# A change to a kernel

A Trainium2 kernel in raw Bass. Each change is traced through the code before it is run; then its result is given, and at the end why.

## The inputs

The reference program's inputs, by name, type and shape:

~~~text
x: float32 [4, 512, 512]
ctx_1024: float32 [4, 512, 256]
L0_attn_w_q: float32 [512, 512]
L0_attn_w_k: float32 [512, 512]
L0_attn_w_v: float32 [512, 512]
L0_attn_w_o: float32 [512, 512]
L0_xattn_in_proj_w: float32 [512, 256]
L0_xattn_conv_w: float32 [512, 4]
L0_xattn_conv_b: float32 [512]
L0_xattn_x_proj_w: float32 [48, 512]
L0_xattn_dt_proj_w: float32 [512, 16]
L0_xattn_dt_proj_b: float32 [512]
L0_xattn_A_log: float32 [512, 16]
L0_xattn_D: float32 [512]
L0_ffn_router_w: float32 [8, 512]
L0_ffn_w_gate: float32 [8, 352, 512]
L0_ffn_w_up: float32 [8, 352, 512]
L0_ffn_w_down: float32 [8, 512, 352]
~~~

## The kernel

This version passes the check below. Parts that the changes do not touch are left out, as marked.

~~~python
from contextlib import ExitStack
import concourse.bass as bass
from concourse import mybir
P = 128
NB, S, E = 4, 512, 512
KT = E // P
TOK = NB * S
TT = TOK // P
TB = S // P
HD, HG = 32, 4
NG = 4
NST = 16
DCX, KC = 256, 2
DC = 4
DR = 16
NBC = 2 * NST
XR = 3 * NBC + DR
TURNS = NB * NG
NE, FI = 8, 352
FK = 3
FL = FI - 2 * P
TILES = (2 * TOK) // P + NE
EPS = 1e-5
ROUND = 1.5 * 2.0**23
KB = 1024
FRONT_DVE, JOIN_DVE = 37, 29
ALU = mybir.AluOpType
ACT = mybir.ActivationFunctionType
AX = mybir.AxisListType.X
# ... lines 30 to 32 left out
U32 = mybir.dt.uint32
MAX_STEP = [[m for m in range(16) if 2 + m // 4 == n] for n in range(NST)]
AT_STEP = [[i for i in range(16) if 7 + i * 9 // 16 == n] for n in range(NST)]
HEAD_STEP = [9, 11, 13, NST]
NDA, NBS, NH, NHC, NPT = 4, 3, 3, 3, 3
class Chain:
    def __init__(self, eng, sem):
        self.eng, self.sem, self.done, self.at, self.n, self.per = eng, sem, 0, 0, 0, None
    def turn(self, i, per):
        self.at, self.n, self.per = i * per + self.done, 0, per
    def ended(self, turns):
        assert self.n == self.per, (self.n, self.per)
        self.done, self.n, self.per = self.done + turns * self.per, 0, None
        self.at = self.done
    def mark(self, ins):
        ins.then_inc(self.sem, 1)
        self.n += 1
        if self.per is None:
            self.done, self.at, self.n = self.done + 1, self.done + 1, 0
        return self.at + self.n
    def link(self, ins):
        self.eng.wait_ge(self.sem, self.mark(ins))
def apart(eng, steps):
    eng.sem_inc(steps, 1)
def decoder_layer(nc, x, ctx_t, w_attn_t, in_w_t, ssm_par, xp_t, dt_w_t, router_t, wg_t, wu_t, wd_t,
                  k_square, k_sel, k_shift, k_route, out):
    x_tok = x.rearrange("b (t p) c -> b p t c", p=P)
    with ExitStack() as ctx:
        base = (nc.sbuf_base + 63) // 64 * 64
        def at(name, offset, shape, dt):
            return nc.alloc_sbuf_tensor_at(name, shape, dt, offset=base + int(offset))
        def psum(name, shape, dt):
            return ctx.enter_context(nc.psum_tensor(name, shape, dt))
        def sem(name):
            return ctx.enter_context(nc.semaphore(name))
        o = 0
        def take(name, shape, dt, size):
            nonlocal o
            t = at(name, o, shape, dt)
            o += size
            return t
        delta = take("delta", [P, 2, S], F32, 4 * KB)
        du = take("du", [P, 2, S], F32, 4 * KB)
        dA = take("dA", [P, NDA, S], F32, NDA * 2 * KB)
        dBu = take("dBu", [P, NDA, S], F32, NDA * 2 * KB)
        Bs = take("Bs", [P, NBS, S], F32, NBS * 2 * KB)
        hC = take("hC", [P, NHC, S], F32, NHC * 2 * KB)
        qf = take("qf", [P, S], F32, 2 * KB)
        kf = take("kf", [P, S], F32, 2 * KB)
        vf = take("vf", [P, TB, HG, HD + 1], F32, 2112)
        pT = take("pT", [P, NPT, S], F32, NPT * 2 * KB)
        sp_ab = take("sp_ab", [P, S], F32, 2 * KB)
        sp_ex = take("sp_ex", [P, S], F32, 2 * KB)
        sp_u1 = take("sp_u1", [P, S], F32, 2 * KB)
        sp_ln = take("sp_ln", [P, S], F32, 2 * KB)
        sp_r = take("sp_r", [P, S], F32, 2 * KB)
        sp_one = take("sp_one", [P, 1], F32, 32)
        dt_wc = take("dt_wc", [XR, P], F32, 512)
        mT = take("mT", [P, S], BF16, KB)
        xqT = take("xqT", [P, KT, TOK], BF16, 16 * KB)
        scale_row = take("scale_row", [P, TOK], F32, 8 * KB)
        assert o <= 88 * KB, o
        f_junk = at("f_junk", 0, [P, KT, E], F32)
        f_xc = at("f_xc", 8 * KB, [P, TB, E], F32)
        f_xm = at("f_xm", 16 * KB, [P, TB, E], F32)
# ... lines 98 to 105 left out
        bcs = at("bcs", 120 * KB, [3 * NBC, TOK], BF16)
        dt_w = at("dt_w", 124 * KB, [XR, E], F32)
        in_w = at("in_w", 126 * KB, [P, KC, E], F32)
        h = at("h", 126 * KB, [P, NH, S], F32)
        xp_w = at("xp_w", 130 * KB, [P, NG, XR], F32)
        Du = at("Du", 134 * KB, [P, S], F32)
        zeros = at("zeros", 132 * KB, [P, E], F32)
        j_z = at("j_z", 120 * KB, [P, TB, E], F32)
        j_x = at("j_x", 128 * KB, [P, TB, E], F32)
        wT = at("wT", 136 * KB, [P, 4, KT, E], BF16)
# ... lines 116 to 121 left out
        identF = take("identF", [P, P], F32, 512)
# ... lines 123 to 125 left out
        triB = take("triB", [P, P], BF16, 256)
        onesF = take("onesF", [P, P], F32, 512)
        onesB = take("onesB", [P, P], BF16, 256)
        sel = take("sel", [3 * NBC, NBC, P], BF16, 8 * KB)
        shift = take("shift", [P, HG, P], BF16, KB)
        par = take("par", [P, NG, DC + 3 + NST], F32, 384)
        negA = take("negA", [P, NG, NST], F32, 256)
# ... lines 133 to 201 left out
        ps_misc, ps_sc, ps_o, ps_y, ps_C, ps_B = bank[0], bank[1:3], bank[3], bank[4], bank[5:7], bank[7]
        slots_x = nc.dram_tensor("slots_x", (TILES * P, E), F32, kind="Internal").ap()
        slots_y = nc.dram_tensor("slots_y", (TILES * P, E), F32, kind="Internal").ap()
        d_const, d_ssm, d_ctx = sem("d_const"), sem("d_ssm"), sem("d_ctx")
        d_w = [sem(f"d_w{i}") for i in range(4)]
        d_x = [sem(f"d_x{i}") for i in range(NB)]
        d_zero, d_route = sem("d_zero"), sem("d_route")
        consts, zeroed = sem("consts"), sem("zeroed")
        wabs_done, wsum_done, wt_done = sem("wabs_done"), sem("wsum_done"), sem("wt_done")
        negA_done = sem("negA_done")
        dve_steps, act_steps, pe_steps = sem("dve_steps"), sem("act_steps"), sem("pe_steps")
# ... lines 213 to 216 left out
            sem, ("f_in", "f_inev", "f_conv", "f_silu", "f_xd", "f_xdev", "f_split"))
        dt_ps, dt_abs, dt_exp, dt_u1, dt_ln, dt_relu, dt_done, du_done = map(
            sem, ("dt_ps", "dt_abs", "dt_exp", "dt_u1", "dt_ln", "dt_relu", "dt_done", "du_done"))
        dA_done, B_ps, B_ev, dBu_done, scan_done, C_ps, hC_done, y_acc, y_ps, y_ev, Du_done = map(
            sem, ("dA_done", "B_ps", "B_ev", "dBu_done", "scan_done", "C_ps", "hC_done", "y_acc",
                  "y_ps", "y_ev", "Du_done"))
        q_ps, q_ev, k_ps, k_ev, v_ps, v_ev, s_ps, max_done, mhl_done, mT_ps, mT_ev = map(
            sem, ("q_ps", "q_ev", "k_ps", "k_ev", "v_ps", "v_ev", "s_ps", "max_done", "mhl_done",
                  "mT_ps", "mT_ev"))
        st_ps, exp_done, pv_done, o_ev, dtw_ev = map(sem, ("st_ps", "exp_done", "pv_done", "o_ev", "dtw_ev"))
        main_done = sem("main_done")
        d_jx, j_used, j_quant, j_tr, j_trev, j_proj, j_x1, j_stats, j_rstd, j_silu, j_zt, j_gate, j_x2 = map(
            sem, ("d_jx", "j_used", "j_quant", "j_tr", "j_trev", "j_proj", "j_x1", "j_stats", "j_rstd",
                  "j_silu", "j_zt", "j_gate", "j_x2"))
        j_stats2, j_rstd2, j_nm2, j_norm, j_nt, j_ntev, j_lg, j_lgev = map(
            sem, ("j_stats2", "j_rstd2", "j_nm2", "j_norm", "j_nt", "j_ntev", "j_lg", "j_lgev"))
# ... lines 233 to 238 left out
        e_tr, e_trev, e_g, e_silu, e_act, e_at, e_atev, e_d, e_dev = map(
            sem, ("e_tr", "e_trev", "e_g", "e_silu", "e_act", "e_at", "e_atev", "e_d", "e_dev"))
# ... lines 241 to 246 left out
        def _(sp):
            for w in range(4):
                sp.dma_start(w_stage[:, w], w_attn_t[w].rearrange("(k p) o -> p k o", p=P)).then_inc(d_w[w], 16)
            sp.dma_start(c_sq[:], k_square.rearrange("k p c -> p k c")).then_inc(d_const, 16)
            sp.dma_start(c_sel[:], k_sel).then_inc(d_const, 16)
            sp.dma_start(c_shift[:], k_shift).then_inc(d_const, 16)
            sp.dma_start(par[:], ssm_par.rearrange("(g p) c -> p g c", p=P)).then_inc(d_ssm, 16)
            sp.dma_start(in_w[:], in_w_t.rearrange("(k p) o -> p k o", p=P)).then_inc(d_ssm, 16)
            sp.dma_start(dt_w[:], dt_w_t).then_inc(d_ssm, 16)
            sp.dma_start(xp_w[:], xp_t.rearrange("(g p) c -> p g c", p=P)).then_inc(d_ssm, 16)
            sp.dma_start(rw[:], router_t.rearrange("(k p) e -> p k e", p=P)).then_inc(d_const, 16)
            for b in range(NB):
                sp.dma_start(xa[:, b * TB:(b + 1) * TB], x_tok[b]).then_inc(d_x[b], 16)
            sp.dma_start(f_ctx[:], ctx_t.rearrange("b (k p) l -> p (b k) l", p=P).rearrange(
                "p (b k) l -> p b k l", k=KC)).then_inc(d_ctx, 16)
            sp.wait_ge(zeroed, 1)
            sp.dma_start(slots_x.rearrange("(t p) c -> p t c", p=P),
                         zeros[:, None, :].broadcast_to([P, TILES, E])).then_inc(d_zero, 16)
            sp.wait_ge(main_done, 4)
            with sp.Fori(0, NB) as b:
                sp.wait_ge(j_used, b + 1)
                sp.dma_start(j_x[:], x_tok[b]).then_inc(d_jx, 16)
            sp.dma_start(wg[:], wg_t.rearrange("e (k p) i -> p (e k) i", p=P).rearrange(
                "p (e k) i -> p e k i", k=KT)).then_inc(d_wg, 16)
            sp.dma_start(wu[:], wu_t.rearrange("e (k p) i -> p (e k) i", p=P).rearrange(
                "p (e k) i -> p e k i", k=KT)).then_inc(d_wu, 16)
            sp.wait_ge(j_lgev, NB + 1)
            sp.dma_start(c_route[:], k_route).then_inc(d_route, 16)
            for c in range(2):
                sp.dma_start(wd[:, :, c], wd_t[:, c * P:(c + 1) * P, :].rearrange("e p o -> p e o")).then_inc(d_wd, 16)
            sp.dma_start(wd[0:FL, :, 2], wd_t[:, 2 * P:FI, :].rearrange("e p o -> p e o")).then_inc(d_wd, 16)
            for c in range(4):
                sp.wait_ge(sc_done[c], 8 * TT)
            slots_xt = slots_x.rearrange("(t p) c -> t p c", p=P)
            with sp.Fori(0, TILES // 2) as i:
                for c in range(2):
                    sp.wait_ge(e_tr, i * 2 + c + 1)
                    sp.dma_start(e_x[:, c], slots_xt[i * 2 + c]).then_inc(d_ex[c], 16)
            for c in range(4):
                sp.wait_ge(d_out[c], 16 * (TT // 4))
        @block.gpsimd
        def _(pool):
            own = Chain(pool, pool_own)
            nc.gpsimd.memset(zeros[:], 0.0).then_inc(zeroed, 1)
            nc.gpsimd.memset(onesF[:], 1.0).then_inc(consts, 1)
            nc.gpsimd.memset(onesB[:], 1.0).then_inc(consts, 1)
            own.link(nc.gpsimd.memset(halfs[:], -0.5))
            pool.sem_inc(dBu_done, NBS)
            with pool.Fori(0, NB) as b:
                pool.wait_ge(f_stats, b + 1)
                nc.gpsimd.tensor_tensor(rstd[:], vare[:], halfs[:], ALU.pow).then_inc(f_rstd, 1)
            def softplus_end(nx, par_, i):
                pool.wait_ge(dt_u1, i)
                own.link(nc.gpsimd.tensor_tensor(sp_ab[:], sp_u1[:], sp_one[:, 0:1].broadcast_to([P, S]), ALU.subtract))
                own.link(nc.gpsimd.tensor_tensor(sp_ex[:], sp_ex[:], sp_ab[:], ALU.subtract))
                pool.wait_ge(dt_relu, i)
                own.link(nc.gpsimd.tensor_tensor(sp_ab[:], sp_ex[:], sp_r[:], ALU.add))
                pool.wait_ge(dt_ln, i)
                own.link(nc.gpsimd.tensor_tensor(delta[:, par_], sp_ab[:], sp_ln[:], ALU.add))
                pool.sem_inc(dt_done, 1)
                nc.gpsimd.tensor_tensor(du[:, par_], delta[:, par_], uy[:, nx], ALU.mult).then_inc(du_done, 1)
            pool.wait_ge(f_split, NB)
            own.link(nc.gpsimd.memset(sp_one[:], 1.0))
            softplus_end(0, 0, 1)
            with pool.Fori(0, TURNS // 2) as pair:
              own.turn(pair, 8)
              for c in range(2):
                it = pair * 2 + c
                pool.wait_ge(du_done, it + 1)
                for n in range(NST):
                    pool.wait_ge(B_ev, it * NST + n + 2)
                    pool.wait_ge(scan_done, it * NST + n + 1)
                    nc.gpsimd.tensor_tensor(dBu[:, n % NDA], du[:, c], Bs[:, n % NBS],
                                            ALU.mult).then_inc(dBu_done, 1)
                    if n == 10:
                        softplus_end((it + 1) % TURNS, 1 - c, it + 2)
            own.ended(TURNS // 2)
            pool.wait_ge(du_done, TURNS + 1)
            pool.sem_inc(main_done, 1)
            with pool.Fori(0, NB) as b:
                pool.wait_ge(j_stats, b + 1)
                nc.gpsimd.tensor_tensor(rstd[:], vare[:], halfs[:], ALU.pow).then_inc(j_rstd, 1)
                pool.wait_ge(j_stats2, b + 1)
                nc.gpsimd.tensor_tensor(rs2[:, bass.ts(b, TB)], vare[:], halfs[:], ALU.pow).then_inc(j_rstd2, 1)
            pool.wait_ge(r_slots, 1)
            pool.wait_ge(d_zero, 16)
            for t in range(TT):
                pool.wait_ge(r_norm, t + 1)
                for j in range(2):
                    pool.indirect_dma_start(
                        out=slots_x, out_offset=bass.IndirectOffsetOnAxis(ap=slot[:, j, t:t + 1], axis=0),
                        in_=j_n4[:, t % 4], in_offset=None).then_inc(sc_done[t % 4], 16)
            for c in range(2):
                pool.wait_ge(d_ey[c], 16 * (TILES // 2) + 16)
            for t in range(TT):
                if t >= 4:
                    pool.wait_ge(o_done, t - 3)
                for j in range(2):
                    pool.indirect_dma_start(
                        out=o_r[:, t % 4, j], out_offset=None, in_=slots_y,
                        in_offset=bass.IndirectOffsetOnAxis(ap=slot[:, j, t:t + 1], axis=0)).then_inc(g_row[t % 4], 16)
        @block.scalar
        def _(act):
# ... lines 350 to 361 left out
            with act.Fori(0, NB) as b:
# ... lines 363 to 376 left out
                for g in range(NG):
                    act.wait_ge(f_conv, b * NG + g + 1)
                    nc.scalar.activation(uy[:, b * NG + g], f_cv[:, g % 2], ACT.Silu).then_inc(f_silu, 1)
                act.wait_ge(f_xd, b + 1)
                nc.scalar.activation(xd[:, bass.ts(b, S)], bank[5][0:XR, :], ACT.Copy).then_inc(f_xdev, 1)
            dtb = DC + 1
            def softplus_mid(g, i):
                act.wait_ge(dt_relu, i)
                nc.scalar.activation(sp_ab[:], ps_misc[:], ACT.Abs, bias=par[:, g, dtb:dtb + 1]).then_inc(dt_abs, 1)
                act.wait_ge(dt_abs, i)
                nc.scalar.activation(sp_ex[:], sp_ab[:], ACT.Exp, scale=-1.0).then_inc(dt_exp, 1)
                act.wait_ge(dt_exp, i)
                nc.scalar.activation(sp_u1[:], sp_ex[:], ACT.Copy, bias=1.0).then_inc(dt_u1, 1)
                act.wait_ge(dt_u1, i)
                nc.scalar.activation(sp_ln[:], sp_u1[:], ACT.Ln).then_inc(dt_ln, 1)
            act.wait_ge(f_split, NB)
            softplus_mid(0, 1)
            act.wait_ge(vf_ones, 1)
            with act.Fori(0, TURNS) as it:
                b, g = it // NG, it % NG
                act.wait_ge(dt_done, it + 1)
                for n in range(NST):
                    act.wait_ge(scan_done, it * NST + n + 1)
                    nc.scalar.activation(dA[:, n % NDA], delta[:, it % 2], ACT.Exp,
                                         scale=negA[:, g, n:n + 1]).then_inc(dA_done, 1)
                    act.wait_ge(B_ps, it * NST + n + 1)
                    act.wait_ge(dBu_done, it * NST + n + 1)
                    nc.scalar.activation(Bs[:, n % NBS], ps_B[:], ACT.Copy).then_inc(B_ev, 1)
                    if n == 0:
                        act.wait_ge(y_ps, it + 1)
                        nc.scalar.activation(Du[:], uy[:, it], ACT.Identity,
                                             scale=par[:, g, DC + 2:DC + 3]).then_inc(Du_done, 1)
                    if n == 3:
                        act.wait_ge(v_ps, it + 1)
# ... lines 411 to 415 left out
                    if n == 5:
                        nc.scalar.activation(dt_wc[:], dt_w[:, bass.ds((it + 1) % NG * P, P)], ACT.Copy).then_inc(dtw_ev, 1)
                    if n == 7:
                        act.wait_ge(mT_ps, it + 1)
                        nc.scalar.activation(mT[0:2 * HG], ps_misc.bitcast(BF16)[0:2 * HG, 0:S], ACT.Copy).then_inc(mT_ev, 1)
                    if n == 9:
                        softplus_mid((it + 1) % NG, it + 2)
                    for i in AT_STEP[n]:
                        hh, kt = i // TB, i % TB
                        w = S - kt * P
                        act.wait_ge(st_ps, it * 16 + i + 1)
                        act.wait_ge(pv_done, it * 16 + i + 1)
                        nc.scalar.activation(pT[:, i % NPT, 0:w], ps_sc[i % 2][:, 0:w], ACT.Exp).then_inc(exp_done, 1)
                act.wait_ge(y_ps, it + 2)
                apart(act, act_steps)
                nc.scalar.activation(uy[:, it], ps_y[:], ACT.Copy).then_inc(y_ev, 1)
            act.wait_ge(y_ev, TURNS + 1)
            act.sem_inc(main_done, 1)
            with act.Fori(0, NB) as b:
# ... lines 435 to 445 left out
                def norm_back(t):
                    act.wait_ge(j_nt, b * TB + t + 3)
                    nc.scalar.activation(j_nT[:, t % 2], bank[5 + t % 2][:], ACT.Copy).then_inc(j_ntev, 1)
# ... lines 449 to 465 left out
            def transposed(j, c):
                act.wait_ge(e_tr, j + 3)
                act.wait_ge(e_g, j + 1)
                nc.scalar.activation(e_xT[:, c], bank[0][:], ACT.Copy).then_inc(e_trev, 1)
            def silu(j, c):
                act.wait_ge(e_g, j + 3)
                act.wait_ge(e_act, j + 1)
                nc.scalar.activation(e_s[:, c], bank[1 + c][:, 0:FI], ACT.Silu).then_inc(e_silu, 1)
            def store(j, c):
                act.wait_ge(e_dev, j + 3)
                act.dma_start(slots_yt[j], e_y[:, c]).then_inc(d_ey[c], 16)
# ... lines 477 to 491 left out
        @block.tensor
        def _(pe):
            mm = nc.tensor.matmul
            for free, count in ((y_acc, NHC), (y_ps, 1), (pv_done, NPT), (j_zt, 1), (j_nt, 2), (e_tr, 2),
                                (e_g, 2), (e_at, 2), (e_d, 2)):
                pe.sem_inc(free, count)
            pe.wait_ge(consts, 3)
            pe.wait_ge(wabs_done, 4)
            mm(bank[6][:, 0:4], onesF[:], wstat[:, 0, :], start=True, stop=True).then_inc(wsum_done, 1)
            pe.wait_ge(d_ssm, 64)
            pe.wait_ge(d_ctx, 16)
# ... lines 503 to 525 left out
            pe.wait_ge(wt_done, 4)
            pe.wait_ge(vf_ones, 1)
            mm(ps_misc[:], dt_w[:, 0:P], xd[:, 0:S], start=True, stop=True).then_inc(dt_ps, 1)
            with pe.Fori(0, TURNS) as it:
                b, g = it // NG, it % NG
                def accumulate(n):
                    pe.wait_ge(hC_done, it * NST + n + 3)
                    if n == 0:
                        pe.wait_ge(y_ev, it + 1)
                    for t in range(TB):
                        last = mm(ps_y[:, t * P:(t + 1) * P], hC[:, n % NHC, t * P:(t + 1) * P], identF[:],
                                  start=n == 0 and t == 0, stop=False, is_transpose=True, skip_group_check=True)
                    last.then_inc(y_acc, 1)
                def scores(m):
                    hh, qt = m // TB, m % TB
                    if m == 0:
                        pe.wait_ge(exp_done, it * 16 + 1)
                        pe.wait_ge(k_ev, it + 1)
                    if m >= 2:
                        pe.wait_ge(max_done, it * 16 + m - 1)
                    w = (qt + 1) * P
                    r = slice(hh * HD, (hh + 1) * HD)
                    mm(ps_sc[m % 2][:, 0:w], qf[r, qt * P:(qt + 1) * P], kf[r, 0:w],
                       start=True, stop=False, skip_group_check=True)
                    mm(ps_sc[m % 2][:, w - P:w], identB[:], maskQ[:], start=False, stop=True,
                       skip_group_check=True).then_inc(s_ps, 1)
                def scores_t(i):
                    hh, kt = i // TB, i % TB
# ... lines 554 to 556 left out
                    if i >= 2:
                        pe.wait_ge(exp_done, it * 16 + i)
                    w = S - kt * P
                    r = slice(hh * HD, (hh + 1) * HD)
                    mm(ps_sc[i % 2][:, 0:w], kf[r, kt * P:(kt + 1) * P], qf[r, kt * P:S],
                       start=True, stop=False, skip_group_check=True)
                    mm(ps_sc[i % 2][:, 0:P], identB[:], maskK[:], start=False, stop=False, skip_group_check=True)
                    mm(ps_sc[i % 2][:, 0:w], shift[:, hh], mT[:, kt * P:S], start=False, stop=True,
                       skip_group_check=True).then_inc(st_ps, 1)
                def values(i):
                    hh, kt = i // TB, i % TB
                    pe.wait_ge(exp_done, it * 16 + i + 2)
                    if kt == 0:
                        pe.wait_ge(o_ev, it * HG + hh + 1)
                    for qt in range(kt, TB):
                        last = mm(ps_o[:, qt * (HD + 1):(qt + 1) * (HD + 1)], pT[:, i % NPT, (qt - kt) * P:(qt - kt + 1) * P],
                                  vf[:, kt, hh], start=kt == 0 and qt == 0, stop=kt == qt, skip_group_check=True)
                    last.then_inc(pv_done, 1)
                for n in range(NST):
                    pe.wait_ge(B_ev, it * NST + n + 1)
                    mm(ps_B[:], sel[:, n], bcs[:, bass.ds(b * S, S)], start=True, stop=True).then_inc(B_ps, 1)
                    pe.wait_ge(hC_done, it * NST + n + 1)
                    mm(ps_C[n % 2][:], sel[:, NST + n], bcs[:, bass.ds(b * S, S)], start=True, stop=True).then_inc(C_ps, 1)
                    if n >= 2:
                        accumulate(n - 2)
                    if n == 0:
                        pe.wait_ge(dt_abs, it + 1)
                        pe.wait_ge(dt_relu, it + 1)
                        for k in range(KT):
                            last = mm(ps_misc[:], wT[:, 0, k, bass.ds(g * P, P)], xqT[:, k, bass.ds(b * S, S)],
# ... lines 587 to 614 left out
                    if n == 7:
                        pe.wait_ge(mT_ev, it + 1)
                        pe.wait_ge(dtw_ev, it + 1)
                        mm(ps_misc[:], dt_wc[:], xd[:, bass.ds((it + 1) % TURNS // NG * S, S)],
                           start=True, stop=True).then_inc(dt_ps, 1)
                values(15)
                accumulate(14)
                accumulate(15)
                pe.wait_ge(Du_done, it + 1)
                for t in range(TB):
                    last = mm(ps_y[:, t * P:(t + 1) * P], Du[:, t * P:(t + 1) * P], identF[:],
                              start=False, stop=True, is_transpose=True, skip_group_check=True)
                last.then_inc(y_ps, 1)
            pe.wait_ge(y_ps, TURNS + 1)
            pe.sem_inc(main_done, 1)
            with pe.Fori(0, NB) as b:
                for t in range(TB):
# ... lines 632 to 650 left out
                def logits(t):
                    pe.wait_ge(j_ntev, b * TB + t + 3)
                    for k in range(KT):
                        last = mm(bank[7][:, t * NE:(t + 1) * NE], j_nT[:, t % 2, k * P:(k + 1) * P], rw[:, k],
                                  start=k == 0, stop=k == KT - 1)
                    return last
# ... lines 657 to 673 left out
            def rows_t(j, c, half):
                pe.wait_ge(d_ex[c], half * 16 + 16)
                pe.wait_ge(e_trev, j + 1)
                for k in range(KT):
                    last = nc.tensor.transpose(bank[0][:, k * P:(k + 1) * P], e_x[:, c, k * P:(k + 1) * P], identF[:])
                last.then_inc(e_tr, 1)
            def gate_up(j, c):
                pe.wait_ge(e_trev, j + 2)
                pe.wait_ge(e_act, j + 1)
                apart(pe, pe_steps)
                e = pe.value_load(tile_e[0:1, bass.ds(j, 1)], min_val=0, max_val=NE - 1)
                for k in range(KT):
                    mm(bank[1 + c][:, 0:FI], e_xT[:, c, k * P:(k + 1) * P], wg[:, e, k], start=k == 0, stop=k == KT - 1)
                for k in range(KT):
                    last = mm(bank[3 + c][:, 0:FI], e_xT[:, c, k * P:(k + 1) * P], wu[:, e, k],
                              start=k == 0, stop=k == KT - 1)
                last.then_inc(e_g, 1)
            def act_t(j, c):
                pe.wait_ge(e_act, j + 3)
                pe.wait_ge(e_atev, j + 1)
                for f in range(FK):
                    w = P if f < FK - 1 else FL
                    last = nc.tensor.transpose(bank[5][0:w, f * P:(f + 1) * P], e_a[:, c, f * P:f * P + w], identF[:])
                last.then_inc(e_at, 1)
            def down(j, c):
                pe.wait_ge(e_atev, j + 2)
                pe.wait_ge(e_dev, j + 1)
                apart(pe, pe_steps)
                e = pe.value_load(tile_e[0:1, bass.ds(j, 1)], min_val=0, max_val=NE - 1)
                for f in range(FK):
                    w = P if f < FK - 1 else FL
                    last = mm(bank[6 + c][:], e_aT[0:w, c, f], wd[0:w, e, f], start=f == 0, stop=f == FK - 1)
                last.then_inc(e_d, 1)
# ... lines 707 to 725 left out
        def _(dve):
# ... lines 727 to 729 left out
                                (j_lgev, 1), (e_act, 2), (e_atev, 1), (e_dev, 2)):
                dve.sem_inc(free, count)
            own.link(v.memset(f_xp[:, :, 0:DC - 1], 0.0))
            dve.wait_ge(d_const, 64)
            v.tensor_copy(identF[:], c_sq[:, 0])
            v.tensor_copy(identB[:], c_sq[:, 0])
            v.tensor_copy(maskQ[:], c_sq[:, 1])
# ... lines 737 to 751 left out
            with dve.Fori(0, NB) as b:
# ... lines 753 to 797 left out
                apart(dve, dve_steps)
                v.tensor_copy(bcs[2 * NBC:, cols], f_r1[2 * NBC:3 * NBC]).then_inc(f_split, 1)
            own.ended(NB)
            def relu(g, i):
                dve.wait_ge(dt_ps, i)
                v.tensor_scalar(sp_r[:], ps_misc[:], par[:, g, DC + 1:DC + 2], 0.0, ALU.add, ALU.max).then_inc(dt_relu, 1)
            dve.wait_ge(f_split, NB)
            v.memset(mT[:], 0.0)
            v.memset(vf[:, :, :, HD:], 1.0).then_inc(vf_ones, 1)
            relu(0, 1)
            with dve.Fori(0, TURNS) as it:
                own.turn(it, 1 + HG)
                b, g = it // NG, it % NG
                def times_C(n):
                    dve.wait_ge(scan_done, it * NST + n + 1 + NDA)
                    dve.wait_ge(C_ps, it * NST + n + 1)
                    dve.wait_ge(y_acc, it * NST + n + 1)
                    v.tensor_tensor(hC[:, n % NHC], h[:, n % NH], ps_C[n % 2][:], ALU.mult).then_inc(hC_done, 1)
                def head_out(hh):
                    dve.wait_ge(pv_done, it * 16 + (hh + 1) * TB + NPT)
                    po = ps_o[:, 0:TB * (HD + 1)].rearrange("p (t d) -> p t d", d=HD + 1)
                    own.link(v.reciprocal(rden[:], po[:, :, HD]))
                    v.tensor_tensor(xa[:, bass.ts(b, TB), bass.ds(g * P + hh * HD, HD)], po[:, :, 0:HD],
                                    rden[:, :, None].broadcast_to([P, TB, HD]), ALU.mult).then_inc(o_ev, 1)
                for n in range(NST):
                    dve.wait_ge(hC_done, it * NST + n + 2 - NH + 1)
                    dve.wait_ge(dA_done, it * NST + n + 1)
                    dve.wait_ge(dBu_done, it * NST + n + 1 + NBS)
                    v.tensor_tensor_scan(h[:, n % NH], dA[:, n % NDA], dBu[:, n % NDA], 0.0,
                                         ALU.mult, ALU.add).then_inc(scan_done, 1)
                    if n >= 1:
                        times_C(n - 1)
                    if n == 0:
                        dve.wait_ge(q_ps, it + 1)
                        v.scalar_tensor_tensor(out=qf[:], in0=ps_misc[:], scalar=cqk[:, 0:1],
                                               in1=scale_row[:, bass.ts(b, S)], op0=ALU.mult, op1=ALU.mult).then_inc(q_ev, 1)
                    if n == 1:
                        dve.wait_ge(k_ps, it + 1)
                        v.tensor_tensor(kf[:], ps_misc[:], scale_row[:, bass.ts(b, S)], ALU.mult).then_inc(k_ev, 1)
                    for m in MAX_STEP[n]:
                        hh, qt = m // TB, m % TB
                        dve.wait_ge(s_ps, it * 16 + m + 1)
                        v.tensor_reduce(mx[:, qt, hh:hh + 1], ps_sc[m % 2][:, 0:(qt + 1) * P], AX, ALU.max).then_inc(max_done, 1)
                    if n == 5:
                        dve.wait_ge(max_done, it * 16 + 16)
                        own.link(v.tensor_copy(mhl[:, :, 0:HG], mx[:]))
                        v.tensor_tensor(mhl[:, :, HG:], mx[:], mhl[:, :, 0:HG], ALU.subtract).then_inc(mhl_done, 1)
                    if n == 8:
                        relu((it + 1) % NG, it + 2)
                    if n in HEAD_STEP:
                        head_out(HEAD_STEP.index(n))
                times_C(NST - 1)
# ... lines 850 to 853 left out
            def stats(b, done):
                apart(dve, dve_steps)
                for t in range(TB):
                    own.mark(v.bn_stats(bn6[:, t], xa[:, b * TB + t]))
                dve.wait_ge(dve_own, own.at + own.n)
                apart(dve, dve_steps)
                for t in range(TB):
                    own.mark(v.bn_aggr(mv[:, t], bn6[:, t]))
                dve.wait_ge(dve_own, own.at + own.n)
                v.tensor_scalar(vare[:], mv[:, :, 1], EPS, None, ALU.add).then_inc(done, 1)
# ... lines 864 to 900 left out
            def over_e(a):
                return a[:, :, None].broadcast_to([P, TT, NE])
# ... lines 903 to 946 left out
            def act(j, c):
                dve.wait_ge(e_silu, j + 1)
                dve.wait_ge(e_at, j + 1)
                v.tensor_tensor(e_a[:, c], e_s[:, c], bank[3 + c][:, 0:FI], ALU.mult).then_inc(e_act, 1)
            def act_back(j, c):
                dve.wait_ge(e_at, j + 3)
                dve.wait_ge(e_d, j + 1)
                v.tensor_copy(e_aT[:, c, 0:FK - 1], bank[5][:, 0:(FK - 1) * P].rearrange("p (f c) -> p f c", c=P))
                v.tensor_copy(e_aT[0:FL, c, FK - 1], bank[5][0:FL, (FK - 1) * P:FK * P]).then_inc(e_atev, 1)
            def rows_out(j, c, half):
                dve.wait_ge(e_d, j + 3)
                dve.wait_ge(d_ey[c], half * 16 + 16)
                v.tensor_copy(e_y[:, c], bank[6 + c][:]).then_inc(e_dev, 1)
# ... lines 960 to 981 left out
def kernel(x, ctx_1024, L0_attn_w_q, L0_attn_w_k, L0_attn_w_v, L0_attn_w_o, L0_xattn_in_proj_w, L0_xattn_conv_w,
# ... lines 983 to 1006 left out
    a["k_sel"] = np.tile(np.eye(NBC, dtype=f), (3, 1))
    sh = np.zeros((P, HG, P), f)
    for r in range(2 * HG):
        sh[r, r % HG] = -1
    a["k_shift"] = sh
    keep = np.ones((NE, TT), f)
    keep[:, 0] = 0
    row = np.concatenate([np.tile(np.arange(NE, dtype=f), TT), keep.ravel(), np.repeat(np.arange(TILES, dtype=f), NE)])
    a["k_route"] = np.tile(row, (P, 1))
    nc = bacc.Bacc("TRN2", target_bir_lowering=False, num_devices=1)
    arrays = {f"in_{n}": np.ascontiguousarray(v) for n, v in a.items()}
    args = {n: nc.dram_tensor(f"in_{n}", v.shape, mybir.dt.from_np(v.dtype), kind="ExternalInput").ap()
            for n, v in a.items()}
    out = nc.dram_tensor("out", (TOK, E), F32, kind="ExternalOutput").ap()
# ... lines 1021 to 1024 left out
~~~

## The check

Each version is built for the chip and then run in the instruction-level simulator with its race detector on. The run must end, and the outputs must be finite and agree with the reference within bounds. A version can fail by a data race, a semaphore race, a deadlock, NaN or inf, wrong values, a read of memory that it has not written, or a refusal by the build. The simulator fills memory that was never written with NaN and refuses most reads of bytes that still belong to an earlier tile.

## Change 1, to the kernel above

~~~diff
--- before.py
+++ after.py
@@ -33,8 +33,9 @@
 U32 = mybir.dt.uint32
 MAX_STEP = [[m for m in range(16) if 2 + m // 4 == n] for n in range(NST)]
 AT_STEP = [[i for i in range(16) if 7 + i * 9 // 16 == n] for n in range(NST)]
+QZ_STEP = {4: [0], 5: [1], 9: [2], 11: [3]}
 HEAD_STEP = [9, 11, 13, NST]
-NDA, NBS, NH, NHC, NPT = 4, 3, 3, 3, 3
+NDA, NBS, NH, NHC, NPT = 4, 4, 3, 4, 3
 class Chain:
     def __init__(self, eng, sem):
         self.eng, self.sem, self.done, self.at, self.n, self.per = eng, sem, 0, 0, 0, None
@@ -55,7 +56,7 @@
 def apart(eng, steps):
     eng.sem_inc(steps, 1)
 def decoder_layer(nc, x, ctx_t, w_attn_t, in_w_t, ssm_par, xp_t, dt_w_t, router_t, wg_t, wu_t, wd_t,
-                  k_square, k_sel, k_shift, k_route, out):
+                  k_square, k_sel, k_shift, k_head, k_route, out):
     x_tok = x.rearrange("b (t p) c -> b p t c", p=P)
     with ExitStack() as ctx:
         base = (nc.sbuf_base + 63) // 64 * 64
@@ -79,19 +80,19 @@
         hC = take("hC", [P, NHC, S], F32, NHC * 2 * KB)
         qf = take("qf", [P, S], F32, 2 * KB)
         kf = take("kf", [P, S], F32, 2 * KB)
+        q16 = take("q16", [P, S], BF16, KB)
+        k16 = take("k16", [P, S], BF16, KB)
         vf = take("vf", [P, TB, HG, HD + 1], F32, 2112)
         pT = take("pT", [P, NPT, S], F32, NPT * 2 * KB)
         sp_ab = take("sp_ab", [P, S], F32, 2 * KB)
         sp_ex = take("sp_ex", [P, S], F32, 2 * KB)
         sp_u1 = take("sp_u1", [P, S], F32, 2 * KB)
-        sp_ln = take("sp_ln", [P, S], F32, 2 * KB)
-        sp_r = take("sp_r", [P, S], F32, 2 * KB)
         sp_one = take("sp_one", [P, 1], F32, 32)
         dt_wc = take("dt_wc", [XR, P], F32, 512)
         mT = take("mT", [P, S], BF16, KB)
         xqT = take("xqT", [P, KT, TOK], BF16, 16 * KB)
         scale_row = take("scale_row", [P, TOK], F32, 8 * KB)
-        assert o <= 88 * KB, o
+        assert o <= 86 * KB, o
         f_junk = at("f_junk", 0, [P, KT, E], F32)
         f_xc = at("f_xc", 8 * KB, [P, TB, E], F32)
         f_xm = at("f_xm", 16 * KB, [P, TB, E], F32)
@@ -109,6 +110,7 @@
         h = at("h", 126 * KB, [P, NH, S], F32)
         xp_w = at("xp_w", 130 * KB, [P, NG, XR], F32)
         Du = at("Du", 134 * KB, [P, S], F32)
+        qz = [at("qz0", 86 * KB, [P, S], F32), at("qz1", 132 * KB, [P, S], F32)]
         zeros = at("zeros", 132 * KB, [P, E], F32)
         j_z = at("j_z", 120 * KB, [P, TB, E], F32)
         j_x = at("j_x", 128 * KB, [P, TB, E], F32)
@@ -126,6 +128,7 @@
         triB = take("triB", [P, P], BF16, 256)
         onesF = take("onesF", [P, P], F32, 512)
         onesB = take("onesB", [P, P], BF16, 256)
+        headm = take("headm", [P, HG], F32, 32)
         sel = take("sel", [3 * NBC, NBC, P], BF16, 8 * KB)
         shift = take("shift", [P, HG, P], BF16, KB)
         par = take("par", [P, NG, DC + 3 + NST], F32, 384)
@@ -217,12 +220,13 @@
             sem, ("f_in", "f_inev", "f_conv", "f_silu", "f_xd", "f_xdev", "f_split"))
         dt_ps, dt_abs, dt_exp, dt_u1, dt_ln, dt_relu, dt_done, du_done = map(
             sem, ("dt_ps", "dt_abs", "dt_exp", "dt_u1", "dt_ln", "dt_relu", "dt_done", "du_done"))
-        dA_done, B_ps, B_ev, dBu_done, scan_done, C_ps, hC_done, y_acc, y_ps, y_ev, Du_done = map(
+        dA_done, B_ps, B_ev, dBu_done, scan_done, C_ps, hC_done, y_acc, y_ev, Du_done = map(
             sem, ("dA_done", "B_ps", "B_ev", "dBu_done", "scan_done", "C_ps", "hC_done", "y_acc",
-                  "y_ps", "y_ev", "Du_done"))
+                  "y_ev", "Du_done"))
         q_ps, q_ev, k_ps, k_ev, v_ps, v_ev, s_ps, max_done, mhl_done, mT_ps, mT_ev = map(
             sem, ("q_ps", "q_ev", "k_ps", "k_ev", "v_ps", "v_ev", "s_ps", "max_done", "mhl_done",
                   "mT_ps", "mT_ev"))
+        q16_done, k16_done, qz_done = sem("q16_done"), sem("k16_done"), sem("qz_done")
         st_ps, exp_done, pv_done, o_ev, dtw_ev = map(sem, ("st_ps", "exp_done", "pv_done", "o_ev", "dtw_ev"))
         main_done = sem("main_done")
         d_jx, j_used, j_quant, j_tr, j_trev, j_proj, j_x1, j_stats, j_rstd, j_silu, j_zt, j_gate, j_x2 = map(
@@ -250,6 +254,7 @@
             sp.dma_start(c_sq[:], k_square.rearrange("k p c -> p k c")).then_inc(d_const, 16)
             sp.dma_start(c_sel[:], k_sel).then_inc(d_const, 16)
             sp.dma_start(c_shift[:], k_shift).then_inc(d_const, 16)
+            sp.dma_start(headm[:], k_head).then_inc(d_const, 16)
             sp.dma_start(par[:], ssm_par.rearrange("(g p) c -> p g c", p=P)).then_inc(d_ssm, 16)
             sp.dma_start(in_w[:], in_w_t.rearrange("(k p) o -> p k o", p=P)).then_inc(d_ssm, 16)
             sp.dma_start(dt_w[:], dt_w_t).then_inc(d_ssm, 16)
@@ -300,9 +305,9 @@
                 own.link(nc.gpsimd.tensor_tensor(sp_ab[:], sp_u1[:], sp_one[:, 0:1].broadcast_to([P, S]), ALU.subtract))
                 own.link(nc.gpsimd.tensor_tensor(sp_ex[:], sp_ex[:], sp_ab[:], ALU.subtract))
                 pool.wait_ge(dt_relu, i)
-                own.link(nc.gpsimd.tensor_tensor(sp_ab[:], sp_ex[:], sp_r[:], ALU.add))
+                own.link(nc.gpsimd.tensor_tensor(sp_ab[:], sp_ex[:], du[:, par_], ALU.add))
                 pool.wait_ge(dt_ln, i)
-                own.link(nc.gpsimd.tensor_tensor(delta[:, par_], sp_ab[:], sp_ln[:], ALU.add))
+                own.link(nc.gpsimd.tensor_tensor(delta[:, par_], delta[:, par_], sp_ab[:], ALU.add))
                 pool.sem_inc(dt_done, 1)
                 nc.gpsimd.tensor_tensor(du[:, par_], delta[:, par_], uy[:, nx], ALU.mult).then_inc(du_done, 1)
             pool.wait_ge(f_split, NB)
@@ -380,7 +385,7 @@
                 act.wait_ge(f_xd, b + 1)
                 nc.scalar.activation(xd[:, bass.ts(b, S)], bank[5][0:XR, :], ACT.Copy).then_inc(f_xdev, 1)
             dtb = DC + 1
-            def softplus_mid(g, i):
+            def softplus_mid(g, i, to):
                 act.wait_ge(dt_relu, i)
                 nc.scalar.activation(sp_ab[:], ps_misc[:], ACT.Abs, bias=par[:, g, dtb:dtb + 1]).then_inc(dt_abs, 1)
                 act.wait_ge(dt_abs, i)
@@ -388,22 +393,30 @@
                 act.wait_ge(dt_exp, i)
                 nc.scalar.activation(sp_u1[:], sp_ex[:], ACT.Copy, bias=1.0).then_inc(dt_u1, 1)
                 act.wait_ge(dt_u1, i)
-                nc.scalar.activation(sp_ln[:], sp_u1[:], ACT.Ln).then_inc(dt_ln, 1)
+                nc.scalar.activation(delta[:, to], sp_u1[:], ACT.Ln).then_inc(dt_ln, 1)
             act.wait_ge(f_split, NB)
-            softplus_mid(0, 1)
+            nc.scalar.preload_act_table_set("natural_log_exp_and_others")
+            softplus_mid(0, 1, 0)
             act.wait_ge(vf_ones, 1)
+            act.wait_ge(B_ps, 1)
+            nc.scalar.activation(Bs[:, 0], ps_B[:], ACT.Copy).then_inc(B_ev, 1)
+            act.wait_ge(dt_done, 1)
+            for n in range(2):
+                nc.scalar.activation(dA[:, n], delta[:, 0], ACT.Exp, scale=negA[:, 0, n:n + 1]).then_inc(dA_done, 1)
             with act.Fori(0, TURNS) as it:
                 b, g = it // NG, it % NG
-                act.wait_ge(dt_done, it + 1)
                 for n in range(NST):
-                    act.wait_ge(scan_done, it * NST + n + 1)
-                    nc.scalar.activation(dA[:, n % NDA], delta[:, it % 2], ACT.Exp,
-                                         scale=negA[:, g, n:n + 1]).then_inc(dA_done, 1)
-                    act.wait_ge(B_ps, it * NST + n + 1)
-                    act.wait_ge(dBu_done, it * NST + n + 1)
-                    nc.scalar.activation(Bs[:, n % NBS], ps_B[:], ACT.Copy).then_inc(B_ev, 1)
+                    act.wait_ge(B_ps, it * NST + n + 2)
+                    act.wait_ge(dBu_done, it * NST + n + 2)
+                    nc.scalar.activation(Bs[:, (n + 1) % NBS], ps_B[:], ACT.Copy).then_inc(B_ev, 1)
+                    if n == NST - 2:
+                        act.wait_ge(dt_done, it + 2)
+                    act.wait_ge(scan_done, it * NST + n + 3)
+                    nx = it if n < NST - 2 else it + 1
+                    nc.scalar.activation(dA[:, (n + 2) % NDA], delta[:, nx % 2], ACT.Exp,
+                                         scale=negA[:, nx % NG, (n + 2) % NST:(n + 2) % NST + 1]).then_inc(dA_done, 1)
                     if n == 0:
-                        act.wait_ge(y_ps, it + 1)
+                        act.wait_ge(y_acc, it * NST + NHC)
                         nc.scalar.activation(Du[:], uy[:, it], ACT.Identity,
                                              scale=par[:, g, DC + 2:DC + 3]).then_inc(Du_done, 1)
                     if n == 3:
@@ -419,14 +432,14 @@
                         act.wait_ge(mT_ps, it + 1)
                         nc.scalar.activation(mT[0:2 * HG], ps_misc.bitcast(BF16)[0:2 * HG, 0:S], ACT.Copy).then_inc(mT_ev, 1)
                     if n == 9:
-                        softplus_mid((it + 1) % NG, it + 2)
+                        softplus_mid((it + 1) % NG, it + 2, (it + 1) % 2)
                     for i in AT_STEP[n]:
                         hh, kt = i // TB, i % TB
                         w = S - kt * P
                         act.wait_ge(st_ps, it * 16 + i + 1)
-                        act.wait_ge(pv_done, it * 16 + i + 1)
+                        act.wait_ge(pv_done, it * 16 + (i + 1 if i else NPT))
                         nc.scalar.activation(pT[:, i % NPT, 0:w], ps_sc[i % 2][:, 0:w], ACT.Exp).then_inc(exp_done, 1)
-                act.wait_ge(y_ps, it + 2)
+                act.wait_ge(y_acc, it * NST + NST + NHC)
                 apart(act, act_steps)
                 nc.scalar.activation(uy[:, it], ps_y[:], ACT.Copy).then_inc(y_ev, 1)
             act.wait_ge(y_ev, TURNS + 1)
@@ -492,7 +505,7 @@
         @block.tensor
         def _(pe):
             mm = nc.tensor.matmul
-            for free, count in ((y_acc, NHC), (y_ps, 1), (pv_done, NPT), (j_zt, 1), (j_nt, 2), (e_tr, 2),
+            for free, count in ((y_acc, NHC), (pv_done, NPT), (j_zt, 1), (j_nt, 2), (e_tr, 2),
                                 (e_g, 2), (e_at, 2), (e_d, 2)):
                 pe.sem_inc(free, count)
             pe.wait_ge(consts, 3)
@@ -526,6 +539,7 @@
             pe.wait_ge(wt_done, 4)
             pe.wait_ge(vf_ones, 1)
             mm(ps_misc[:], dt_w[:, 0:P], xd[:, 0:S], start=True, stop=True).then_inc(dt_ps, 1)
+            mm(ps_B[:], sel[:, 0], bcs[:, 0:S], start=True, stop=True).then_inc(B_ps, 1)
             with pe.Fori(0, TURNS) as it:
                 b, g = it // NG, it % NG
                 def accumulate(n):
@@ -534,18 +548,19 @@
                         pe.wait_ge(y_ev, it + 1)
                     for t in range(TB):
                         last = mm(ps_y[:, t * P:(t + 1) * P], hC[:, n % NHC, t * P:(t + 1) * P], identF[:],
-                                  start=n == 0 and t == 0, stop=False, is_transpose=True, skip_group_check=True)
+                                  start=n == 0 and t == 0, stop=n == NST - 1, is_transpose=True, skip_group_check=True)
                     last.then_inc(y_acc, 1)
                 def scores(m):
                     hh, qt = m // TB, m % TB
                     if m == 0:
                         pe.wait_ge(exp_done, it * 16 + 1)
-                        pe.wait_ge(k_ev, it + 1)
+                        pe.wait_ge(q16_done, it + 1)
+                        pe.wait_ge(k16_done, it + 1)
                     if m >= 2:
                         pe.wait_ge(max_done, it * 16 + m - 1)
                     w = (qt + 1) * P
                     r = slice(hh * HD, (hh + 1) * HD)
-                    mm(ps_sc[m % 2][:, 0:w], qf[r, qt * P:(qt + 1) * P], kf[r, 0:w],
+                    mm(ps_sc[m % 2][:, 0:w], q16[r, qt * P:(qt + 1) * P], k16[r, 0:w],
                        start=True, stop=False, skip_group_check=True)
                     mm(ps_sc[m % 2][:, w - P:w], identB[:], maskQ[:], start=False, stop=True,
                        skip_group_check=True).then_inc(s_ps, 1)
@@ -557,8 +572,9 @@
                     if i >= 2:
                         pe.wait_ge(exp_done, it * 16 + i)
                     w = S - kt * P
-                    r = slice(hh * HD, (hh + 1) * HD)
-                    mm(ps_sc[i % 2][:, 0:w], kf[r, kt * P:(kt + 1) * P], qf[r, kt * P:S],
+                    if kt == 0:
+                        pe.wait_ge(qz_done, it * HG + hh + 1)
+                    mm(ps_sc[i % 2][:, 0:w], kf[:, kt * P:(kt + 1) * P], qz[hh % 2][:, kt * P:S],
                        start=True, stop=False, skip_group_check=True)
                     mm(ps_sc[i % 2][:, 0:P], identB[:], maskK[:], start=False, stop=False, skip_group_check=True)
                     mm(ps_sc[i % 2][:, 0:w], shift[:, hh], mT[:, kt * P:S], start=False, stop=True,
@@ -573,12 +589,18 @@
                                   vf[:, kt, hh], start=kt == 0 and qt == 0, stop=kt == qt, skip_group_check=True)
                     last.then_inc(pv_done, 1)
                 for n in range(NST):
-                    pe.wait_ge(B_ev, it * NST + n + 1)
-                    mm(ps_B[:], sel[:, n], bcs[:, bass.ds(b * S, S)], start=True, stop=True).then_inc(B_ps, 1)
+                    pe.wait_ge(B_ev, it * NST + n + 2)
+                    b_n = b if n < NST - 1 else (it + 1) % TURNS // NG
+                    mm(ps_B[:], sel[:, (n + 1) % NST], bcs[:, bass.ds(b_n * S, S)], start=True, stop=True).then_inc(B_ps, 1)
                     pe.wait_ge(hC_done, it * NST + n + 1)
                     mm(ps_C[n % 2][:], sel[:, NST + n], bcs[:, bass.ds(b * S, S)], start=True, stop=True).then_inc(C_ps, 1)
                     if n >= 2:
                         accumulate(n - 2)
+                    if n == 4:
+                        pe.wait_ge(Du_done, it + 1)
+                        for t in range(TB):
+                            mm(ps_y[:, t * P:(t + 1) * P], Du[:, t * P:(t + 1) * P], identF[:], start=False, stop=False,
+                               is_transpose=True, skip_group_check=True)
                     if n == 0:
                         pe.wait_ge(dt_abs, it + 1)
                         pe.wait_ge(dt_relu, it + 1)
@@ -617,15 +639,10 @@
                         pe.wait_ge(dtw_ev, it + 1)
                         mm(ps_misc[:], dt_wc[:], xd[:, bass.ds((it + 1) % TURNS // NG * S, S)],
                            start=True, stop=True).then_inc(dt_ps, 1)
-                values(15)
                 accumulate(14)
                 accumulate(15)
-                pe.wait_ge(Du_done, it + 1)
-                for t in range(TB):
-                    last = mm(ps_y[:, t * P:(t + 1) * P], Du[:, t * P:(t + 1) * P], identF[:],
-                              start=False, stop=True, is_transpose=True, skip_group_check=True)
-                last.then_inc(y_ps, 1)
-            pe.wait_ge(y_ps, TURNS + 1)
+                values(15)
+            pe.wait_ge(y_acc, TURNS * NST + NHC)
             pe.sem_inc(main_done, 1)
             with pe.Fori(0, NB) as b:
                 for t in range(TB):
@@ -730,7 +747,7 @@
                                 (j_lgev, 1), (e_act, 2), (e_atev, 1), (e_dev, 2)):
                 dve.sem_inc(free, count)
             own.link(v.memset(f_xp[:, :, 0:DC - 1], 0.0))
-            dve.wait_ge(d_const, 64)
+            dve.wait_ge(d_const, 80)
             v.tensor_copy(identF[:], c_sq[:, 0])
             v.tensor_copy(identB[:], c_sq[:, 0])
             v.tensor_copy(maskQ[:], c_sq[:, 1])
@@ -798,13 +815,14 @@
                 apart(dve, dve_steps)
                 v.tensor_copy(bcs[2 * NBC:, cols], f_r1[2 * NBC:3 * NBC]).then_inc(f_split, 1)
             own.ended(NB)
-            def relu(g, i):
+            def relu(g, i, to):
                 dve.wait_ge(dt_ps, i)
-                v.tensor_scalar(sp_r[:], ps_misc[:], par[:, g, DC + 1:DC + 2], 0.0, ALU.add, ALU.max).then_inc(dt_relu, 1)
+                v.tensor_scalar(du[:, to], ps_misc[:], par[:, g, DC + 1:DC + 2], 0.0, ALU.add, ALU.max).then_inc(dt_relu, 1)
             dve.wait_ge(f_split, NB)
             v.memset(mT[:], 0.0)
             v.memset(vf[:, :, :, HD:], 1.0).then_inc(vf_ones, 1)
-            relu(0, 1)
+            relu(0, 1, 0)
+            dve.wait_ge(d_zero, 16)
             with dve.Fori(0, TURNS) as it:
                 own.turn(it, 1 + HG)
                 b, g = it // NG, it % NG
@@ -820,7 +838,7 @@
                     v.tensor_tensor(xa[:, bass.ts(b, TB), bass.ds(g * P + hh * HD, HD)], po[:, :, 0:HD],
                                     rden[:, :, None].broadcast_to([P, TB, HD]), ALU.mult).then_inc(o_ev, 1)
                 for n in range(NST):
-                    dve.wait_ge(hC_done, it * NST + n + 2 - NH + 1)
+                    dve.wait_ge(hC_done, it * NST + (n if n else 2))
                     dve.wait_ge(dA_done, it * NST + n + 1)
                     dve.wait_ge(dBu_done, it * NST + n + 1 + NBS)
                     v.tensor_tensor_scan(h[:, n % NH], dA[:, n % NDA], dBu[:, n % NDA], 0.0,
@@ -831,9 +849,15 @@
                         dve.wait_ge(q_ps, it + 1)
                         v.scalar_tensor_tensor(out=qf[:], in0=ps_misc[:], scalar=cqk[:, 0:1],
                                                in1=scale_row[:, bass.ts(b, S)], op0=ALU.mult, op1=ALU.mult).then_inc(q_ev, 1)
+                        dve.wait_ge(q_ev, it + 1)
+                        apart(dve, dve_steps)
+                        v.tensor_copy(q16[:], qf[:]).then_inc(q16_done, 1)
                     if n == 1:
                         dve.wait_ge(k_ps, it + 1)
                         v.tensor_tensor(kf[:], ps_misc[:], scale_row[:, bass.ts(b, S)], ALU.mult).then_inc(k_ev, 1)
+                        dve.wait_ge(k_ev, it + 1)
+                        apart(dve, dve_steps)
+                        v.tensor_copy(k16[:], kf[:]).then_inc(k16_done, 1)
                     for m in MAX_STEP[n]:
                         hh, qt = m // TB, m % TB
                         dve.wait_ge(s_ps, it * 16 + m + 1)
@@ -842,8 +866,15 @@
                         dve.wait_ge(max_done, it * 16 + 16)
                         own.link(v.tensor_copy(mhl[:, :, 0:HG], mx[:]))
                         v.tensor_tensor(mhl[:, :, HG:], mx[:], mhl[:, :, 0:HG], ALU.subtract).then_inc(mhl_done, 1)
+                    if n in QZ_STEP:
+                        for hh in QZ_STEP[n]:
+                            if hh >= 2:
+                                dve.wait_ge(st_ps, it * 16 + (hh - 1) * TB)
+                            else:
+                                dve.wait_ge(exp_done, it * 16 + 1)
+                            v.tensor_scalar(qz[hh % 2][:], qf[:], headm[:, hh:hh + 1], None, ALU.mult).then_inc(qz_done, 1)
                     if n == 8:
-                        relu((it + 1) % NG, it + 2)
+                        relu((it + 1) % NG, it + 2, (it + 1) % 2)
                     if n in HEAD_STEP:
                         head_out(HEAD_STEP.index(n))
                 times_C(NST - 1)
@@ -1009,6 +1040,7 @@
     for r in range(2 * HG):
         sh[r, r % HG] = -1
     a["k_shift"] = sh
+    a["k_head"] = np.repeat(np.eye(HG, dtype=f), HD, axis=0)
     keep = np.ones((NE, TT), f)
     keep[:, 0] = 0
     row = np.concatenate([np.tile(np.arange(NE, dtype=f), TT), keep.ravel(), np.repeat(np.arange(TILES, dtype=f), NE)])
~~~

### Trace

1. Hunks in order.
 - Constants: `QZ_STEP` added; NBS and NHC 3 to 4.
 - SBUF: `q16`, `k16`, `qz`, `headm` added; `sp_ln`, `sp_r` removed; limit 86 KiB.
 - Semaphores: `y_ps` removed; `q16_done`, `k16_done`, `qz_done` added.
 - SP: `headm` load on `d_const`.
 - Pool: relu is read from `du`, ln from `delta`.
 - ACT: table preload; B copied one step ahead, dA two; `Du` and the y copy wait on `y_acc`; first exp waits for NPT.
 - PE: first B hoisted, `Du` transposes moved to n=4, `values(15)` last, scores on bf16, `scores_t` on `qz`.
 - DVE: `d_const` 80, `d_zero` wait, new scan wait, bf16 copies, `qz` products. Host: `k_head`.

2. Space. delta, du, dA, dBu, Bs, hC take 4+4+8+8+8+8 = 40 KiB. qf, kf, q16, k16 add 6, pT 6, three sp buffers 6, mT 1, xqT 16, scale_row 8, giving 83 KiB = 84992. vf 2112, sp_one 32 and dt_wc 512 bring 87648, below 88064. `qz0` covers 86 to 88 KiB. `qz1` covers 132 to 134: h ends at 132, xp_w (1792 bytes) before it, and Du starts at 134. Only `zeros` shares its bytes.

3. Can a `qz1` write hit the DMA still reading `zeros`? DVE has `dve.wait_ge(d_zero, 16)` before the loop, and the full 16 means the transfer is finished. Closed. xqT and scale_row move upward by 2048 bytes; front buffers in lines 98 to 105 are left out and are not judged.

4. `d_const` carries c_sq, c_sel, c_shift, headm, rw: five times 16 is 80, the new DVE wait. `np.repeat(np.eye(HG), HD, axis=0)` is [128,4], row p selecting head p//32, so headm is correct and loaded before use.

5. B ring. PE's first matmul makes B_ps 1; ACT copies to Bs slot 0 and B_ev becomes 2, given the single initial credit that the old waits imply. At it=0, n=0 PE waits B_ev 2 and produces B_1; ACT waits B_ps 2 and fills slot 1; Pool for n=0 waits B_ev 2. At n=3 slot 0 is refilled: `dBu_done` 5 is NBS 4 plus dBu(0). At it=15, n=15 the surplus B waits B_ev 257 (B_15) and selects batch (16%16)//4=0. It is copied by ACT before `main_done`. Slots wrap cleanly since 16%4=0.

6. dA ring. Two exps precede the loop. Step n writes slot (n+2)%4 after scan_done n+3, which with four credits means scan(n-2), the previous user. At n=2 the wait is 5, scan(0), slot 0. At n=14 `dt_done` it+2 comes first, and nx = it+1 picks the other delta. On the last turn this is 17, given by Pool's `softplus_end` at n=10.

7. Does that wait form a cycle? Pool n=10 needs ACT's `softplus_mid` at n=9, which needs DVE relu at n=8, which needs PE's dt at n=7. DVE n=8 needs dA(8), issued by ACT at n=6. ACT n=10 to 13 needs at most scan(11), which Pool feeds after `softplus_end`. No edge goes back.

8. Relu into `du[:, (it+1)%2]` at n=8: its old readers are the dBu of turn it-1. DVE's scan wait at n=8 has seen `dBu_done` it*16+13, beyond all of those. Pool reads it after `dt_relu`, and overwrites it only after linked instructions. Ln into `delta[(it+1)%2]` at n=9: turn it-1's dA exps preceded it on ACT and their scans have completed; Pool's earlier reads precede dBu increments already waited for. Then `delta = delta + sp_ab` follows `dt_ln`; the sum is the same.
 Reuse of sp_ab, sp_ex and sp_u1 is covered by `dt_done` it+1, which ACT awaited at n=14 of the previous turn.

9. h and hC. hC_done appears with two credits. Scan n reuses slot n%3 after hC(n-3), count n. For n=0 slot 0 was last used by n=15, which needs it*16+2: exactly `(n if n else 2)`. For n=2, slot 2 was last used by n=14, covered by that same wait. hC with four slots: `y_acc` n+1 with four credits means accumulate(n-4).

10. Du. ACT writes it at n=0 after `y_acc` it*16+4, so every accumulate of the earlier turn is done. The Du transposes carry no increment; the Trainium skill's TensorE page states that MATMULs complete in program order, so accumulate(15)'s increment covers those of n=4. The bank's only start is n=0, t=0, two steps earlier; stop is on n=15. ACT's y copy waits it*16+20, all sixteen.

11. Could moved `values(15)` escape a wait? ACT's first exp of a turn now waits `pv_done` it*16+3, all earlier values, needed because slot 0 holds both 15 and 0. Its i=1 uses slot 1, last used by 13. vf is rewritten after `v_ps`, later on PE. At the loop's end `y_acc` does not cover `values(15)`, so PE's `main_done` increment alone would be too early for pT. DVE's last head must wait pv_done it*16+19, though its call lies in omitted lines 850 to 853; the HEAD_STEP entry 16 can only run after the printed loop.

12. qz. hh=0 and 1 wait `exp_done` it*16+1, one credit plus all earlier exps, so old `scores_t` reads are over. hh=2 waits st_ps it*16+4, hh=3 waits it*16+8: the slots' previous heads. PE reads after `qz_done` it*4+hh+1. Is there a cycle? By AT_STEP, indices 3 and 7 belong to steps 8 and 10, while DVE waits at 9 and 11; heads 2 and 3 start at 11 and 13. scores_t is partly left out, as is its call site, but the ACT schedule agrees: scores_t(7) needs exp(5), ACT n=9, which needs relu from DVE n=8.

13. q16 and k16: each copy follows a wait on its producer's `q_ev` or `k_ev`, so the same-engine read is not stale, the hazard the Trainium skill's VectorE page describes. PE waits both. Old readers end before q_ps or k_ps of the next turn in PE order. bf16 pairs with bf16; kf and qz are both fp32 on 128 partitions. The zeroed rows give the same head product. Rounded scores affect only the subtracted maximum, which cancels between numerator and denominator column.

14. The preload names a set that holds exp and ln in the Trainium skill. The `kernel` call is partly left out; signature and dictionary order agree. DVE's own count stays 1+HG=5, Pool's 8.

15. No printed line gives a fault. The riskiest new access is the reuse of `qz` under PE reads, closed by `dve.wait_ge(st_ps, it * 16 + (hh - 1) * TB)`; next is pT slot 0, closed by the NPT wait. The remaining doubt is in omitted lines. The forecast is a pass.

Verdict before the run: it passes the check (chance of passing: 80 in 100).

### Result

The version passed the check.

## Why change 1 passed

A near version failed with a data race:

~~~text
RaceCondition: Single-core race (core 0)
WRITE(qz1_87) without proper synchronization with prior op READ(zeros_88) that updates d_zero to 16, but this WRITE only waited on d_zero >= 0. The prior op is SDMA packets on HWDGE queue of SP (qSPDynamicHW) engines 0,1,2,3,4,5,6,7,8,9,10,11,12,13,14,15 (#18 on engine 0).
Prior Instruction I-192 :  SP DMACopy wait:S[zeroed]>=1 out=[dt.float32@slots_x_set:[[512, 128], [65536, 40], [1, 512]]] in=[dt.float32@zeros_88_set:[[512, 128], [0, 40], [1, 512]]] queue=qSPDynamicHW mode=Copy oob_is_err=True cce_op=AluOpType.bypass single_packet=False ant_dge_precooked=True  update:S[d_zero]+=16
[cut]
~~~

From that version to this one (the hunks that bear on the fault; 5 others are left out):

~~~diff
--- before.py
+++ after.py
@@ -824,4 +823,5 @@
             v.memset(vf[:, :, :, HD:], 1.0).then_inc(vf_ones, 1)
             relu(0, 1, 0)
+            dve.wait_ge(d_zero, 16)
             with dve.Fori(0, TURNS) as it:
                 own.turn(it, 1 + HG)
~~~

The easiest place to break is `qz1`. The change puts it at `132 * KB`, the bytes of `zeros`, which SP's DMA broadcasts into `slots_x`. DVE first writes `qz1` at n=5 of turn 0 (`QZ_STEP` gives head 1). That write's own wait, `exp_done` at `it * 16 + 1`, says nothing about the DMA. Only `dve.wait_ge(d_zero, 16)`, placed before the turn loop, orders them. The DMA adds 16 to `d_zero`, and the Trainium skill's DMA page says only the full 16 means that every engine has finished.

The near version lacks that line. Its message names exactly this pair: WRITE(qz1_87) against READ(zeros_88) by I-192, with "this WRITE only waited on d_zero >= 0". The added wait supplies the missing edge. The deciding rule comes from the message and the code: a compute engine's write over bytes that a DMA reads must be ordered after that DMA's completion, shown here by its full count.

The other risks close by count: the `Bs`, `dA`, `hC` and `pT` rings, and `qz` reuse through `st_ps` for heads 2 and 3 and `exp_done` for heads 0 and 1.

On a chip. No chip run of this version is shown, and a pass in the simulator leaves that open.

The trace in hindsight. The forecast was right. Step 3 decided it: it asked whether a `qz1` write can meet the DMA reading `zeros` and closed that with the `d_zero` wait, the line the near version lacked.

Step 2 is false in "Only `zeros` shares its bytes": `j_x` at 128 KiB is [P, 4, 512] fp32, 8 KiB, so it spans 128 to 136 KiB and covers `qz1` as well. SP loads it only after `main_done` reaches 4, and PE's increment follows accumulate(15), which is after every `scores_t` in order.

Step 15 ranked `qz` reuse as riskiest; the near version failed at the `zeros` overlap instead. Steps 3, 11, 12 and 14 leaned on left-out lines; the result settles those doubts for the simulator.

To carry over. When a new SBUF buffer is laid over an address already used, list every tensor whose byte range overlaps it, outstanding DMA sources included, and find on the writing compute engine's path the wait or explicit drain that orders its write after each earlier use.
